# A change to a kernel

A Trainium2 kernel in raw Bass. Each change is traced through the code before it is run; then its result is given, and at the end why.

## The inputs

From the reference program:

~~~python
kernel_name = 'mk_adj_preln_d1_adj_r2_d83e45'
_drawn_inputs = setup_inputs
def setup_inputs(seed: int=0):
    np.random.seed(seed)
    _w = jnp.asarray
    def _rec_inputs():
        import jax
        import jax.numpy as jnp
        _gk = jax.random.key(seed)
        x = -0.0005207 + 1.001 * jax.random.normal(jax.random.fold_in(_gk, 1), (16, 512, 128), jnp.float32)
        _a = jax.random.bernoulli(jax.random.fold_in(_gk, 2), 0.015625, (16, 512, 512))
        _a = jnp.logical_or(_a, jnp.swapaxes(_a, -1, -2))
        _a = jnp.logical_or(_a, jnp.eye(512, dtype=bool))
        _af = _a.astype(jnp.float32)
        _af = _af * jax.random.uniform(jax.random.fold_in(_gk, 3), (16, 512, 512), jnp.float32, 0.05, 1)
        adj = _af
        return (x, adj)
    x, adj = _rec_inputs()
    def _L0_gnn_setup():
        import jax, jax.numpy as jnp
        import numpy as np
        B, N, F = (8, 512, 128)
        OUT, REL = (128, 16)
        NADJ = 7
        key = jax.random.key(seed)
        k0, k1, k2, k3, k4 = jax.random.split(key, 5)
        features = jax.random.normal(k0, (B, N, F), dtype=jnp.float32)
        A1 = jax.random.uniform(k1, (B, N, N), dtype=jnp.float32)
        A2 = jax.random.uniform(k2, (B, N, N), dtype=jnp.float32)
        W = jax.random.normal(k3, (NADJ, F + REL, OUT), dtype=jnp.float32) * 0.05
        W_edges = jnp.ones((NADJ, REL), dtype=jnp.float32)
        b = jax.random.uniform(k4, (N, OUT), dtype=jnp.float32, minval=-0.05, maxval=0.05)
        return {'features': features, 'A1': A1, 'A2': A2, 'W': W, 'W_edges': W_edges, 'b': b}
    _L0_gnn_all = _L0_gnn_setup()
    _L0_gnn_in = {k: v for k, v in _L0_gnn_all.items() if k in ('W', 'W_edges', 'b')}
    del _L0_gnn_all
    return {'x': x, 'adj': adj, 'L0_gnn_W': _L0_gnn_in['W'], 'L0_gnn_W_edges': _L0_gnn_in['W_edges'], 'L0_gnn_b': _L0_gnn_in['b']}
def setup_inputs(seed=0):
    import zlib
    import numpy as np
    out = dict(_drawn_inputs(seed))
    spreads = {'L0_gnn_W_edges': (1.0, 0.2)}
    factors = {'L0_gnn_b': 7.198}
    for name, (base, spread) in spreads.items():
        noise = np.random.default_rng([zlib.crc32(name.encode()), seed]).standard_normal(out[name].shape)
        drawn = base * np.exp(spread * noise) if base else spread * noise
        out[name] = jnp.asarray(drawn.astype(out[name].dtype))
    for name, factor in factors.items():
        out[name] = (out[name] * factor).astype(out[name].dtype)
    return out
~~~

## The kernel

This version passes the check below.

~~~python
from contextlib import ExitStack
import concourse.bass as bass
from concourse import mybir
ALU = mybir.AluOpType
ACT = mybir.ActivationFunctionType
F32 = mybir.dt.float32
F32R = mybir.dt.float32r
EPS = 1e-5
P = 128
H_RELS = (2, 5, 6)
AT_RELS = (3, 4)
A_RELS = (0, 1)
ORDER = H_RELS + AT_RELS + A_RELS
NPROD = len(ORDER)
NPB = 4
ORDER_A = A_RELS + AT_RELS
POOL_CHUNKS = 2
def gnn_kernel(nc: bass.Bass, x: bass.AP, xT: bass.AP, adj: bass.AP, adjT: bass.AP, W: bass.AP,
               W_edgesT: bass.AP, biasT: bass.AP, outT: bass.AP):
    B, N, F = x.shape
    R, FE, O = W.shape
    REL = FE - F
    C = N // P
    assert F == P and O == P and N == C * P and N <= 512 and R == NPROD and B % 2 == 0 and B >= 6
    x_dram = x.rearrange("b (c p) f -> b p c f", p=P)
    adj_dram = adj.rearrange("b (c p) m -> b p c m", p=P)
    adjT_dram = adjT.rearrange("b (c p) n -> b p c n", p=P)
    with ExitStack() as ctx:
        def sb(name, shape, dt=F32):
            return ctx.enter_context(nc.sbuf_tensor(name, shape, dt))
        def pair(name, shape, dt=F32):
            return [sb(f"{name}{i}", shape, dt) for i in range(2)]
        def bank(name):
            return ctx.enter_context(nc.psum_tensor(name, [P, 512], F32))
        def sem(name):
            return ctx.enter_context(nc.semaphore(name))
        x_sb = pair("x_sb", [P, C, F])
        xT_sb = pair("xT_sb", [P, N])
        adj_sb = pair("adj_sb", [P, C, N])
        adjT_sb = pair("adjT_sb", [P, C, N])
        norm = pair("norm", [P, C, F])
        h_hi = pair("h_hi", [P, C, F], F32R)
        h_lo = pair("h_lo", [P, C, F], F32R)
        hT_hi = pair("hT_hi", [P, N], F32R)
        hT_lo = pair("hT_lo", [P, N], F32R)
        a_hi = pair("a_hi", [P, C, N], F32R)
        a_lo = pair("a_lo", [P, C, N], F32R)
        aT_hi = pair("aT_hi", [P, C, N], F32R)
        aT_lo = pair("aT_lo", [P, C, N], F32R)
        x_bias = pair("x_bias", [P, N])
        sums = pair("sums", [P, 2, C])
        sum_parts = pair("sum_parts", [P, C, 2, 2, 2])
        sumsT = pair("sumsT", [8, N], F32R)
        best = pair("best", [P, N])
        o_sb = pair("o_sb", [P, N])
        stats = sb("stats", [P, C, 6])
        mean_var = sb("mean_var", [P, C, 2])
        var_eps = sb("var_eps", [P, C])
        std = sb("std", [P, C])
        rstd = sb("rstd", [P, C])
        wait_carrier = sb("wait_carrier", [P, 1])
        gT_hi = sb("gT_hi", [P, N], F32R)
        gT_lo = sb("gT_lo", [P, N], F32R)
        g_hi = sb("g_hi", [P, N], F32R)
        g_lo = sb("g_lo", [P, N], F32R)
        ident = sb("ident", [P, P])
        w_sb = sb("w_sb", [P, R, O])
        w_hi = sb("w_hi", [P, R, O], F32R)
        w_lo = sb("w_lo", [P, R, O], F32R)
        w_rel = sb("w_rel", [REL, R, O])
        w_edge = sb("w_edge", [REL, R])
        bias_sb = sb("bias_sb", [P, N])
        c_col = sb("c_col", [P, R])
        c_hi = sb("c_hi", [P, R], F32R)
        c_lo = sb("c_lo", [P, R])
        c_parts = sb("c_parts", [P, 4, 2, 2, 2])
        c_rows = sb("c_rows", [8, 4, O], F32R)
        bank_gT = bank("bank_gT")
        bank_g = bank("bank_g")
        bank_h = bank("bank_h")
        bank_s = bank("bank_s")
        bank_p = [bank(f"bank_p{i}") for i in range(NPB)]
        x_in = [sem(f"x_in{i}") for i in range(2)]
        xT_in = [sem(f"xT_in{i}") for i in range(2)]
        adj_in = [sem(f"adj_in{i}") for i in range(2)]
        adjT_in = [sem(f"adjT_in{i}") for i in range(2)]
        stored = [sem(f"stored{i}") for i in range(2)]
        adj0_in = [sem(f"adj0_in{c}") for c in range(C)]
        wrel_in = sem("wrel_in")
        w_in = sem("w_in")
        bias_in = sem("bias_in")
        ident_zeroed = sem("ident_zeroed")
        ident_ready = sem("ident_ready")
        w_hi_ready = sem("w_hi_ready")
        w_lo_ready = sem("w_lo_ready")
        c_psum = sem("c_psum")
        c_step = sem("c_step")
        crow_psum = sem("crow_psum")
        crow_ready = sem("crow_ready")
        stats_done = sem("stats_done")
        aggr_done = sem("aggr_done")
        vareps_ready = sem("vareps_ready")
        std_ready = sem("std_ready")
        rstd_ready = sem("rstd_ready")
        norm_ready = sem("norm_ready")
        hhi_ready = sem("hhi_ready")
        hlo_ready = sem("hlo_ready")
        xb_ready = sem("xb_ready")
        ahi_ready = sem("ahi_ready")
        alo_ready = sem("alo_ready")
        aThi_ready = sem("aThi_ready")
        aTlo_pool = sem("aTlo_pool")
        aTlo_dve = sem("aTlo_dve")
        hT_psum = sem("hT_psum")
        hThi_ready = sem("hThi_ready")
        hTlo_ready = sem("hTlo_ready")
        sumhi_ready = sem("sumhi_ready")
        sumlo_ready = sem("sumlo_ready")
        sumsT_psum = sem("sumsT_psum")
        sumsT_ready = sem("sumsT_ready")
        gT_psum = sem("gT_psum")
        gThi_ready = sem("gThi_ready")
        gTlo_ready = sem("gTlo_ready")
        g_psum = sem("g_psum")
        ghi_ready = sem("ghi_ready")
        glo_ready = sem("glo_ready")
        prod_psum = sem("prod_psum")
        best_begun = sem("best_begun")
        best_done = sem("best_done")
        out_ready = sem("out_ready")
        NBEST = NPROD - 1
        DVE_CHUNKS = C - POOL_CHUNKS
        FIRST, LAST = 2, B - 2
        def landed(b, q, skipped=0):
            return (b - q) * 8 + 16 * (1 - skipped)
        def pipeline(engine_type, step):
            for b in range(FIRST):
                step(b, b % 2, b == 0, False)
            with nc.Fori(FIRST // 2, LAST // 2, engines=[engine_type], hint_back_edge=True) as two:
                for q in range(2):
                    step(two * 2 + q, q, False, False)
            for b in range(LAST, B):
                step(b, b % 2, False, b == B - 1)
        block = ctx.enter_context(nc.Block())
        @block.sync
        def _(sp):
            def load(b, q):
                sp.wait_ge(norm_ready, b - 1)
                sp.dma_start(x_sb[q][:, :, :], x_dram[b]).then_inc(x_in[q], 16)
                sp.wait_ge(alo_ready, (b - 1) * C)
                sp.dma_start(adj_sb[q][:, :, :], adj_dram[b]).then_inc(adj_in[q], 16)
                sp.wait_ge(aTlo_pool, (b - 1) * POOL_CHUNKS)
                sp.wait_ge(aTlo_dve, (b - 1) * DVE_CHUNKS)
                sp.dma_start(adjT_sb[q][:, :, :], adjT_dram[b]).then_inc(adjT_in[q], 16)
                sp.wait_ge(xb_ready, b - 1)
                sp.dma_start(xT_sb[q][:, :], xT[b]).then_inc(xT_in[q], 16)
            def store(b, q):
                sp.wait_ge(out_ready, b + 1)
                sp.dma_start(outT[b], o_sb[q][:, :]).then_inc(stored[q], 16)
            def step(b, q, first, last):
                if not (isinstance(b, int) and b + 2 >= B):
                    load(b + 2, q)
                if not first:
                    store(b - 1, 1 - q)
            sp.dma_start(x_sb[0][:, :, :], x_dram[0]).then_inc(x_in[0], 16)
            for c in range(C):
                sp.dma_start(adj_sb[0][:, c, :], adj_dram[0][:, c, :]).then_inc(adj0_in[c], 16)
            sp.dma_start(w_sb[:, :, :], W[:, :F, :].rearrange("r f o -> f r o")).then_inc(w_in, 16)
            sp.dma_start(w_edge[:, :], W_edgesT).then_inc(wrel_in, 16)
            sp.dma_start(w_rel[:, :, :], W[:, F:, :].rearrange("r d o -> d r o")).then_inc(wrel_in, 16)
            sp.dma_start(adjT_sb[0][:, :, :], adjT_dram[0]).then_inc(adjT_in[0], 16)
            sp.dma_start(xT_sb[0][:, :], xT[0]).then_inc(xT_in[0], 16)
            sp.dma_start(bias_sb[:, :], biasT).then_inc(bias_in, 16)
            sp.dma_start(x_sb[1][:, :, :], x_dram[1]).then_inc(x_in[1], 16)
            sp.dma_start(adj_sb[1][:, :, :], adj_dram[1]).then_inc(adj_in[1], 16)
            sp.dma_start(adjT_sb[1][:, :, :], adjT_dram[1]).then_inc(adjT_in[1], 16)
            sp.dma_start(xT_sb[1][:, :], xT[1]).then_inc(xT_in[1], 16)
            pipeline(mybir.EngineType.SP, step)
            store(B - 1, (B - 1) % 2)
            for q in range(2):
                sp.wait_ge(stored[q], 16 * (B // 2))
        @block.gpsimd
        def _(pool):
            def split_adj_lo(b, q, again):
                if again:
                    pool.wait_ge(gT_psum, b - 1)
                for c in range(C):
                    pool.wait_ge(ahi_ready, b * C + c + 1)
                    nc.gpsimd.tensor_tensor(a_lo[q][:, c, :], adj_sb[q][:, c, :], a_hi[q][:, c, :].bitcast(F32),
                                            ALU.subtract).then_inc(alo_ready, 1)
            def split_adjT_lo(b, q, again):
                if again:
                    pool.wait_ge(g_psum, b - 1)
                for c in range(POOL_CHUNKS):
                    pool.wait_ge(aThi_ready, b * C + c + 1)
                    nc.gpsimd.tensor_tensor(aT_lo[q][:, c, :], adjT_sb[q][:, c, :], aT_hi[q][:, c, :].bitcast(F32),
                                            ALU.subtract).then_inc(aTlo_pool, 1)
            def add_bias(b, q, again):
                pool.wait_ge(xT_in[q], landed(b, q))
                if again:
                    pool.wait_ge(out_ready, b - 1)
                nc.gpsimd.tensor_tensor(x_bias[q][:, :], xT_sb[q][:, :], bias_sb[:, :], ALU.add).then_inc(xb_ready, 1)
            def finish(b, q, again):
                pool.wait_ge(xb_ready, b + 1)
                if again:
                    pool.wait_ge(stored[q], landed(b, q, 1))
                pool.wait_ge(best_done, (b + 1) * NBEST)
                nc.gpsimd.tensor_tensor(o_sb[q][:, :], best[q][:, :], x_bias[q][:, :], ALU.add).then_inc(out_ready, 1)
            def step(b, q, first, last):
                nb, nq, again = b + 1, 1 - q, not first
                if not first:
                    finish(b - 1, nq, not (isinstance(b, int) and b <= 2))
                if not last:
                    split_adj_lo(nb, nq, again)
                    add_bias(nb, nq, again)
                    split_adjT_lo(nb, nq, again)
            nc.gpsimd.memset(ident[:, :], 0.0).then_inc(ident_zeroed, 1)
            pool.wait_ge(ident_zeroed, 1)
            nc.gpsimd.affine_select(out=ident[:, :], in_=ident[:, :], compare_op=ALU.not_equal, fill=1.0,
                                    base=0, pattern=[[-1, P]], channel_multiplier=1).then_inc(ident_ready, 1)
            split_adj_lo(0, 0, False)
            split_adjT_lo(0, 0, False)
            pool.wait_ge(bias_in, 16)
            add_bias(0, 0, False)
            pipeline(mybir.EngineType.Pool, step)
            finish(B - 1, (B - 1) % 2, True)
        @block.scalar
        def _(act):
            def std_of(b):
                act.wait_ge(vareps_ready, b + 1)
                nc.scalar.activation(std[:, :], var_eps[:, :], ACT.Sqrt).then_inc(std_ready, 1)
            def split_adj(b, q, chunks, again):
                for c in chunks:
                    if isinstance(b, int) and b == 0:
                        act.wait_ge(adj0_in[c], 16)
                    elif c == 0:
                        act.wait_ge(adj_in[q], landed(b, q, 1 - q))
                    if again and c == 0:
                        act.wait_ge(gT_psum, b - 1)
                        act.wait_ge(sumlo_ready, b - 1)
                    nc.scalar.activation(a_hi[q][:, c, :], adj_sb[q][:, c, :], ACT.Copy,
                                         accum_out=sums[q][:, 0, c:c + 1]).then_inc(ahi_ready, 1)
            def split_adjT(b, q, again):
                act.wait_ge(adjT_in[q], landed(b, q))
                if again:
                    act.wait_ge(g_psum, b - 1)
                for c in range(C):
                    nc.scalar.activation(aT_hi[q][:, c, :], adjT_sb[q][:, c, :], ACT.Copy,
                                         accum_out=sums[q][:, 1, c:c + 1]).then_inc(aThi_ready, 1)
            def split_h(b, q, again):
                act.wait_ge(norm_ready, b + 1)
                if again:
                    act.wait_ge(g_psum, b - 1)
                nc.scalar.activation(h_hi[q][:, :, :], norm[q][:, :, :], ACT.Relu).then_inc(hhi_ready, 1)
            def split_hT(b, q, again):
                act.wait_ge(hT_psum, b + 1)
                if again:
                    act.wait_ge(prod_psum, (b - 2) * NPROD + len(H_RELS))
                nc.scalar.activation(hT_hi[q][:, :], bank_h[:, 0:N], ACT.Relu).then_inc(hThi_ready, 1)
            def split_gT(b, first):
                act.wait_ge(gT_psum, b + 1)
                if not first:
                    act.wait_ge(prod_psum, b * NPROD - len(A_RELS))
                nc.scalar.activation(gT_hi[:, :], bank_gT[:, 0:N], ACT.Copy).then_inc(gThi_ready, 1)
            def split_g(b, first):
                act.wait_ge(g_psum, b + 1)
                if not first:
                    act.wait_ge(prod_psum, b * NPROD)
                nc.scalar.activation(g_hi[:, :], bank_g[:, 0:N], ACT.Copy).then_inc(ghi_ready, 1)
            def begin_best(b, q, again):
                r = ORDER[0]
                act.wait_ge(prod_psum, b * NPROD + 1)
                if again:
                    act.wait_ge(out_ready, b - 1)
                nc.scalar.activation(best[q][:, :], bank_p[0][:, 0:N], ACT.Identity,
                                     bias=c_col[:, r:r + 1]).then_inc(best_begun, 1)
            def copy_sumsT(b, q, again):
                act.wait_ge(sumsT_psum, b + 1)
                if again:
                    act.wait_ge(prod_psum, (b - 1) * NPROD)
                nc.scalar.activation(sumsT[q][:, :], bank_s[0:8, 0:N], ACT.Copy).then_inc(sumsT_ready, 1)
            def step(b, q, first, last):
                nb, nq, again = b + 1, 1 - q, not first
                if not last:
                    split_adj(nb, nq, range(0, 3), again)
                    std_of(nb)
                split_gT(b, first)
                if not last:
                    split_h(nb, nq, again)
                    split_adj(nb, nq, range(3, C), again)
                begin_best(b, q, not (isinstance(b, int) and b < 2))
                if not last:
                    split_adjT(nb, nq, again)
                split_g(b, first)
                if first:
                    copy_sumsT(0, 0, False)
                if not last:
                    split_hT(nb, nq, again)
                    copy_sumsT(nb, nq, again)
            std_of(0)
            split_adj(0, 0, range(0, 2), False)
            split_h(0, 0, False)
            split_adj(0, 0, range(2, C), False)
            act.wait_ge(w_in, 16)
            nc.scalar.activation(w_hi[:, :, :], w_sb[:, :, :], ACT.Copy).then_inc(w_hi_ready, 1)
            split_hT(0, 0, False)
            split_adjT(0, 0, False)
            act.wait_ge(c_step, 1)
            pipeline(mybir.EngineType.Activation, step)
        @block.vector
        def _(dve):
            def layernorm(b, q, again):
                dve.wait_ge(x_in[q], landed(b, q))
                for c in range(C):
                    last = nc.vector.bn_stats(stats[:, c, :], x_sb[q][:, c, :])
                last.then_inc(stats_done, 1)
                dve.wait_ge(stats_done, b + 1)
                nc.vector.memset(wait_carrier[:, :], 0.0)
                for c in range(C):
                    last = nc.vector.bn_aggr(mean_var[:, c, :], stats[:, c, :])
                last.then_inc(aggr_done, 1)
                dve.wait_ge(aggr_done, b + 1)
                nc.vector.tensor_scalar(var_eps[:, :], mean_var[:, :, 1], EPS, None, ALU.add).then_inc(vareps_ready, 1)
                dve.wait_ge(std_ready, b + 1)
                nc.vector.reciprocal(rstd[:, :], std[:, :]).then_inc(rstd_ready, 1)
                dve.wait_ge(rstd_ready, b + 1)
                if again:
                    dve.wait_ge(hT_psum, b - 1)
                    dve.wait_ge(hhi_ready, b - 1)
                for c in range(C):
                    last = nc.vector.tensor_scalar(norm[q][:, c, :], x_sb[q][:, c, :], mean_var[:, c, 0:1],
                                                   rstd[:, c:c + 1], ALU.subtract, ALU.mult)
                last.then_inc(norm_ready, 1)
            def split_h_lo(b, q):
                dve.wait_ge(hhi_ready, b + 1)
                nc.vector.scalar_tensor_tensor(out=h_lo[q][:, :, :], in0=norm[q][:, :, :], scalar=0.0,
                                               in1=h_hi[q][:, :, :].bitcast(F32), op0=ALU.max,
                                               op1=ALU.subtract).then_inc(hlo_ready, 1)
            def split_hT_lo(b, q):
                dve.wait_ge(hThi_ready, b + 1)
                nc.vector.scalar_tensor_tensor(out=hT_lo[q][:, :], in0=bank_h[:, 0:N], scalar=0.0,
                                               in1=hT_hi[q][:, :].bitcast(F32), op0=ALU.max,
                                               op1=ALU.subtract).then_inc(hTlo_ready, 1)
            def split_adjT_lo(b, q):
                for c in range(POOL_CHUNKS, C):
                    dve.wait_ge(aThi_ready, b * C + c + 1)
                    nc.vector.tensor_tensor(aT_lo[q][:, c, :], adjT_sb[q][:, c, :], aT_hi[q][:, c, :].bitcast(F32),
                                            ALU.subtract).then_inc(aTlo_dve, 1)
            def split_gT_lo(b):
                dve.wait_ge(gThi_ready, b + 1)
                nc.vector.tensor_tensor(gT_lo[:, :], bank_gT[:, 0:N], gT_hi[:, :].bitcast(F32),
                                        ALU.subtract).then_inc(gTlo_ready, 1)
            def split_g_lo(b):
                dve.wait_ge(ghi_ready, b + 1)
                nc.vector.tensor_tensor(g_lo[:, :], bank_g[:, 0:N], g_hi[:, :].bitcast(F32),
                                        ALU.subtract).then_inc(glo_ready, 1)
            def split_sums(b, q, again):
                dve.wait_ge(ahi_ready, (b + 1) * C)
                dve.wait_ge(aThi_ready, (b + 1) * C)
                if again:
                    dve.wait_ge(sumsT_psum, b - 1)
                parts = sum_parts[q]
                s = sums[q][:, :, :].rearrange("p d c -> p c d")
                for copy in range(2):
                    last = nc.vector.tensor_copy(parts[:, :, copy, :, 0].bitcast(F32R), s)
                last.then_inc(sumhi_ready, 1)
                dve.wait_ge(sumhi_ready, b + 1)
                for copy in range(2):
                    last = nc.vector.tensor_tensor(parts[:, :, copy, :, 1], s, parts[:, :, copy, :, 0],
                                                   ALU.subtract)
                last.then_inc(sumlo_ready, 1)
            def take_best(b, q, i):
                r = ORDER[i]
                if i == 1:
                    dve.wait_ge(best_begun, b + 1)
                else:
                    dve.wait_ge(best_done, b * NBEST + i - 1)
                dve.wait_ge(prod_psum, b * NPROD + i + 1)
                if r in H_RELS:
                    op = nc.vector.scalar_tensor_tensor(out=best[q][:, :], in0=bank_p[i % NPB][:, 0:N],
                                                        scalar=c_col[:, r:r + 1], in1=best[q][:, :],
                                                        op0=ALU.add, op1=ALU.max)
                else:
                    op = nc.vector.tensor_tensor(best[q][:, :], bank_p[i % NPB][:, 0:N], best[q][:, :], ALU.max)
                op.then_inc(best_done, 1)
            def step(b, q, first, last):
                nb, nq, again = b + 1, 1 - q, not first
                if not last:
                    layernorm(nb, nq, again)
                split_gT_lo(b)
                if not last:
                    split_h_lo(nb, nq)
                take_best(b, q, 1)
                take_best(b, q, 2)
                if not last:
                    split_adjT_lo(nb, nq)
                    split_sums(nb, nq, again)
                split_g_lo(b)
                if not last:
                    split_hT_lo(nb, nq)
                for i in range(3, NPROD):
                    take_best(b, q, i)
            layernorm(0, 0, False)
            split_h_lo(0, 0)
            nc.vector.memset(c_parts[:, :, :, :, :], 0.0)
            dve.wait_ge(c_psum, 1)
            nc.vector.tensor_copy(c_col[:, :], bank_g[:, 0:R]).then_inc(c_step, 1)
            dve.wait_ge(c_step, 1)
            nc.vector.tensor_copy(c_hi[:, :], c_col[:, :]).then_inc(c_step, 1)
            dve.wait_ge(c_step, 2)
            nc.vector.tensor_tensor(c_lo[:, :], c_col[:, :], c_hi[:, :].bitcast(F32), ALU.subtract).then_inc(c_step, 1)
            dve.wait_ge(c_step, 3)
            for d, rels in enumerate((A_RELS, AT_RELS)):
                for copy, part in enumerate((c_hi[:, :].bitcast(F32), c_lo[:, :])):
                    for s in range(2):
                        last = nc.vector.tensor_copy(c_parts[:, 2 * d:2 * d + 2, copy, d, s],
                                                     part[:, rels[0]:rels[0] + 2])
            last.then_inc(c_step, 1)
            dve.wait_ge(w_hi_ready, 1)
            nc.vector.tensor_tensor(w_lo[:, :, :], w_sb[:, :, :], w_hi[:, :, :].bitcast(F32),
                                    ALU.subtract).then_inc(w_lo_ready, 1)
            split_hT_lo(0, 0)
            dve.wait_ge(crow_psum, 1)
            nc.vector.tensor_copy(c_rows[:, :, :], bank_g[0:8, :].rearrange("k (r o) -> k r o", r=4)
                                  ).then_inc(crow_ready, 1)
            split_adjT_lo(0, 0)
            split_sums(0, 0, False)
            pipeline(mybir.EngineType.DVE, step)
        @block.tensor
        def _(pe):
            def transpose_h(b, q, first):
                pe.wait_ge(norm_ready, b + 1)
                if not first:
                    pe.wait_ge(hTlo_ready, b)
                for c in range(C):
                    last = nc.tensor.transpose(bank_h[:, c * P:(c + 1) * P], norm[q][:, c, :], ident[:, :])
                last.then_inc(hT_psum, 1)
            def transpose_sums(b, q, first):
                if not first:
                    pe.wait_ge(sumsT_ready, b)
                pe.wait_ge(sumlo_ready, b + 1)
                for c in range(C):
                    last = nc.tensor.transpose(bank_s[0:8, c * P:(c + 1) * P],
                                               sum_parts[q][:, c, :, :, :].rearrange("p a b c -> p (a b c)"),
                                               ident[:, :])
                last.then_inc(sumsT_psum, 1)
            def aggregate_T(b, q, first):
                pe.wait_ge(hlo_ready, b + 1)
                if not first:
                    pe.wait_ge(gTlo_ready, b)
                for c in range(C):
                    pe.wait_ge(ahi_ready, b * C + c + 1)
                    nc.tensor.matmul(bank_gT[:, 0:N], h_hi[q][:, c, :], a_hi[q][:, c, :], start=(c == 0), stop=False)
                    nc.tensor.matmul(bank_gT[:, 0:N], h_lo[q][:, c, :], a_hi[q][:, c, :], start=False, stop=False)
                for c in range(C):
                    pe.wait_ge(alo_ready, b * C + c + 1)
                    last = nc.tensor.matmul(bank_gT[:, 0:N], h_hi[q][:, c, :], a_lo[q][:, c, :],
                                            start=False, stop=(c == C - 1))
                last.then_inc(gT_psum, 1)
            def aggregate(b, q, first):
                if not first:
                    pe.wait_ge(glo_ready, b)
                for c in range(C):
                    pe.wait_ge(aThi_ready, b * C + c + 1)
                    nc.tensor.matmul(bank_g[:, 0:N], h_hi[q][:, c, :], aT_hi[q][:, c, :], start=(c == 0), stop=False)
                    nc.tensor.matmul(bank_g[:, 0:N], h_lo[q][:, c, :], aT_hi[q][:, c, :], start=False, stop=False)
                for c in range(C):
                    if c < POOL_CHUNKS:
                        pe.wait_ge(aTlo_pool, b * POOL_CHUNKS + c + 1)
                    else:
                        pe.wait_ge(aTlo_dve, b * DVE_CHUNKS + c - POOL_CHUNKS + 1)
                    last = nc.tensor.matmul(bank_g[:, 0:N], h_hi[q][:, c, :], aT_lo[q][:, c, :],
                                            start=False, stop=(c == C - 1))
                last.then_inc(g_psum, 1)
            def product(b, q, i, first):
                r = ORDER[i]
                dst = bank_p[i % NPB][:, 0:N]
                if i == NPB:
                    pe.wait_ge(best_begun, b + 1)
                elif i > NPB:
                    pe.wait_ge(best_done, b * NBEST + i - NPB)
                elif not first:
                    pe.wait_ge(best_done, b * NBEST)
                if r in H_RELS:
                    pe.wait_ge(hTlo_ready, b + 1)
                    hi, lo = hT_hi[q], hT_lo[q]
                elif r in AT_RELS:
                    pe.wait_ge(gTlo_ready, b + 1)
                    hi, lo = gT_hi, gT_lo
                else:
                    pe.wait_ge(glo_ready, b + 1)
                    hi, lo = g_hi, g_lo
                nc.tensor.matmul(dst, w_hi[:, r, :], hi[:, :], start=True, stop=False)
                nc.tensor.matmul(dst, w_lo[:, r, :], hi[:, :], start=False, stop=False)
                last = nc.tensor.matmul(dst, w_hi[:, r, :], lo[:, :], start=False, stop=(r in H_RELS))
                if r not in H_RELS:
                    pe.wait_ge(sumsT_ready, b + 1)
                    last = nc.tensor.matmul(dst, c_rows[:, ORDER_A.index(r), :], sumsT[q][:, :],
                                            start=False, stop=True)
                last.then_inc(prod_psum, 1)
            def step(b, q, first, last):
                nb, nq = b + 1, 1 - q
                aggregate_T(b, q, first)
                if first:
                    pe.wait_ge(w_lo_ready, 1)
                for i in range(3):
                    product(b, q, i, first)
                aggregate(b, q, first)
                if first:
                    transpose_sums(0, 0, True)
                if not last:
                    transpose_h(nb, nq, False)
                product(b, q, 3, first)
                product(b, q, 4, first)
                if not last:
                    transpose_sums(nb, nq, False)
                product(b, q, 5, first)
                product(b, q, 6, first)
            pe.wait_ge(ident_ready, 1)
            transpose_h(0, 0, True)
            pe.wait_ge(wrel_in, 32)
            for r in range(R):
                last = nc.tensor.matmul(bank_g[:, r:r + 1], w_rel[:, r, :], w_edge[:, r:r + 1], start=True, stop=True)
            last.then_inc(c_psum, 1)
            pe.wait_ge(c_step, 4)
            for k in range(4):
                last = nc.tensor.transpose(bank_g[0:8, k * P:(k + 1) * P],
                                           c_parts[:, k, :, :, :].rearrange("p a b c -> p (a b c)"), ident[:, :])
            last.then_inc(crow_psum, 1)
            pe.wait_ge(crow_ready, 1)
            pipeline(mybir.EngineType.PE, step)
def kernel(x, adj, L0_gnn_W, L0_gnn_W_edges, L0_gnn_b):
    import numpy as np
    import concourse.bacc as bacc
    from concourse.bass_utils import run_bass_kernel_spmd
    batch, nodes, features = x.shape
    given = {
        "x": np.ascontiguousarray(x),
        "xT": np.ascontiguousarray(np.transpose(x, (0, 2, 1))),
        "adj": np.ascontiguousarray(adj),
        "adjT": np.ascontiguousarray(np.transpose(adj, (0, 2, 1))),
        "W": np.ascontiguousarray(L0_gnn_W),
        "W_edgesT": np.ascontiguousarray(np.transpose(L0_gnn_W_edges)),
        "biasT": np.ascontiguousarray(np.transpose(L0_gnn_b)),
    }
    nc = bacc.Bacc("TRN2", target_bir_lowering=False, num_devices=1)
    arrays, args = {}, []
    for name, a in given.items():
        arrays[f"in_{name}_dram"] = a
        args.append(nc.dram_tensor(f"in_{name}_dram", a.shape, mybir.dt.from_np(a.dtype), kind="ExternalInput").ap())
    args.append(nc.dram_tensor("out_0_dram", (batch, features, nodes), F32, kind="ExternalOutput").ap())
    gnn_kernel(nc, *args)
    r = run_bass_kernel_spmd(nc, [arrays], core_ids=[0])
    return np.ascontiguousarray(np.transpose(r.results[0]["out_0_dram"], (0, 2, 1)))
~~~

## The check

Each version is built for the chip and then run in the instruction-level simulator with its race detector on. The run must end, and the outputs must be finite and agree with the reference within bounds. A version can fail by a data race, a semaphore race, a deadlock, NaN or inf, wrong values, a read of memory that it has not written, or a refusal by the build. The simulator fills memory that was never written with NaN and refuses most reads of bytes that still belong to an earlier tile.

## Change 1, to the kernel above

~~~diff
--- before.py
+++ after.py
@@ -14,7 +14,7 @@
 NPROD = len(ORDER)
 NPB = 4
 ORDER_A = A_RELS + AT_RELS
-POOL_CHUNKS = 2
+DVE_CHUNKS = 2
 def gnn_kernel(nc: bass.Bass, x: bass.AP, xT: bass.AP, adj: bass.AP, adjT: bass.AP, W: bass.AP,
                W_edgesT: bass.AP, biasT: bass.AP, outT: bass.AP):
     B, N, F = x.shape
@@ -38,7 +38,7 @@
         xT_sb = pair("xT_sb", [P, N])
         adj_sb = pair("adj_sb", [P, C, N])
         adjT_sb = pair("adjT_sb", [P, C, N])
-        norm = pair("norm", [P, C, F])
+        h = pair("h", [P, C, F])
         h_hi = pair("h_hi", [P, C, F], F32R)
         h_lo = pair("h_lo", [P, C, F], F32R)
         hT_hi = pair("hT_hi", [P, N], F32R)
@@ -49,8 +49,8 @@
         aT_lo = pair("aT_lo", [P, C, N], F32R)
         x_bias = pair("x_bias", [P, N])
         sums = pair("sums", [P, 2, C])
-        sum_parts = pair("sum_parts", [P, C, 2, 2, 2])
-        sumsT = pair("sumsT", [8, N], F32R)
+        sum_parts = pair("sum_parts", [P, C, P // 4, 2, 2], F32R)
+        sumsT = pair("sumsT", [P, N], F32R)
         best = pair("best", [P, N])
         o_sb = pair("o_sb", [P, N])
         stats = sb("stats", [P, C, 6])
@@ -58,12 +58,14 @@
         var_eps = sb("var_eps", [P, C])
         std = sb("std", [P, C])
         rstd = sb("rstd", [P, C])
+        shift = sb("shift", [P, C])
         wait_carrier = sb("wait_carrier", [P, 1])
         gT_hi = sb("gT_hi", [P, N], F32R)
         gT_lo = sb("gT_lo", [P, N], F32R)
         g_hi = sb("g_hi", [P, N], F32R)
         g_lo = sb("g_lo", [P, N], F32R)
         ident = sb("ident", [P, P])
+        ident_r = sb("ident_r", [P, P], F32R)
         w_sb = sb("w_sb", [P, R, O])
         w_hi = sb("w_hi", [P, R, O], F32R)
         w_lo = sb("w_lo", [P, R, O], F32R)
@@ -73,8 +75,8 @@
         c_col = sb("c_col", [P, R])
         c_hi = sb("c_hi", [P, R], F32R)
         c_lo = sb("c_lo", [P, R])
-        c_parts = sb("c_parts", [P, 4, 2, 2, 2])
-        c_rows = sb("c_rows", [8, 4, O], F32R)
+        c_parts = sb("c_parts", [P, 4, P // 4, 2, 2])
+        c_rows = sb("c_rows", [P, 4, O], F32R)
         bank_gT = bank("bank_gT")
         bank_g = bank("bank_g")
         bank_h = bank("bank_h")
@@ -102,7 +104,10 @@
         vareps_ready = sem("vareps_ready")
         std_ready = sem("std_ready")
         rstd_ready = sem("rstd_ready")
-        norm_ready = sem("norm_ready")
+        shift_ready = sem("shift_ready")
+        h_ready = sem("h_ready")
+        identr_ready = sem("identr_ready")
+        parts_zeroed = sem("parts_zeroed")
         hhi_ready = sem("hhi_ready")
         hlo_ready = sem("hlo_ready")
         xb_ready = sem("xb_ready")
@@ -129,7 +134,7 @@
         best_done = sem("best_done")
         out_ready = sem("out_ready")
         NBEST = NPROD - 1
-        DVE_CHUNKS = C - POOL_CHUNKS
+        POOL_CHUNKS = C - DVE_CHUNKS
         FIRST, LAST = 2, B - 2
         def landed(b, q, skipped=0):
             return (b - q) * 8 + 16 * (1 - skipped)
@@ -145,7 +150,7 @@
         @block.sync
         def _(sp):
             def load(b, q):
-                sp.wait_ge(norm_ready, b - 1)
+                sp.wait_ge(h_ready, b - 1)
                 sp.dma_start(x_sb[q][:, :, :], x_dram[b]).then_inc(x_in[q], 16)
                 sp.wait_ge(alo_ready, (b - 1) * C)
                 sp.dma_start(adj_sb[q][:, :, :], adj_dram[b]).then_inc(adj_in[q], 16)
@@ -163,11 +168,11 @@
                 if not first:
                     store(b - 1, 1 - q)
             sp.dma_start(x_sb[0][:, :, :], x_dram[0]).then_inc(x_in[0], 16)
+            sp.dma_start(w_edge[:, :], W_edgesT).then_inc(wrel_in, 16)
+            sp.dma_start(w_rel[:, :, :], W[:, F:, :].rearrange("r d o -> d r o")).then_inc(wrel_in, 16)
             for c in range(C):
                 sp.dma_start(adj_sb[0][:, c, :], adj_dram[0][:, c, :]).then_inc(adj0_in[c], 16)
             sp.dma_start(w_sb[:, :, :], W[:, :F, :].rearrange("r f o -> f r o")).then_inc(w_in, 16)
-            sp.dma_start(w_edge[:, :], W_edgesT).then_inc(wrel_in, 16)
-            sp.dma_start(w_rel[:, :, :], W[:, F:, :].rearrange("r d o -> d r o")).then_inc(wrel_in, 16)
             sp.dma_start(adjT_sb[0][:, :, :], adjT_dram[0]).then_inc(adjT_in[0], 16)
             sp.dma_start(xT_sb[0][:, :], xT[0]).then_inc(xT_in[0], 16)
             sp.dma_start(bias_sb[:, :], biasT).then_inc(bias_in, 16)
@@ -191,7 +196,7 @@
             def split_adjT_lo(b, q, again):
                 if again:
                     pool.wait_ge(g_psum, b - 1)
-                for c in range(POOL_CHUNKS):
+                for c in range(DVE_CHUNKS, C):
                     pool.wait_ge(aThi_ready, b * C + c + 1)
                     nc.gpsimd.tensor_tensor(aT_lo[q][:, c, :], adjT_sb[q][:, c, :], aT_hi[q][:, c, :].bitcast(F32),
                                             ALU.subtract).then_inc(aTlo_pool, 1)
@@ -223,7 +228,6 @@
             pool.wait_ge(bias_in, 16)
             add_bias(0, 0, False)
             pipeline(mybir.EngineType.Pool, step)
-            finish(B - 1, (B - 1) % 2, True)
         @block.scalar
         def _(act):
             def std_of(b):
@@ -240,23 +244,32 @@
                         act.wait_ge(sumlo_ready, b - 1)
                     nc.scalar.activation(a_hi[q][:, c, :], adj_sb[q][:, c, :], ACT.Copy,
                                          accum_out=sums[q][:, 0, c:c + 1]).then_inc(ahi_ready, 1)
-            def split_adjT(b, q, again):
-                act.wait_ge(adjT_in[q], landed(b, q))
-                if again:
-                    act.wait_ge(g_psum, b - 1)
-                for c in range(C):
+            def split_adjT(b, q, chunks, again):
+                for c in chunks:
+                    if c == 0:
+                        act.wait_ge(adjT_in[q], landed(b, q))
+                        if again:
+                            act.wait_ge(g_psum, b - 1)
                     nc.scalar.activation(aT_hi[q][:, c, :], adjT_sb[q][:, c, :], ACT.Copy,
                                          accum_out=sums[q][:, 1, c:c + 1]).then_inc(aThi_ready, 1)
-            def split_h(b, q, again):
-                act.wait_ge(norm_ready, b + 1)
+            def make_h(b, q, again):
+                act.wait_ge(shift_ready, b + 1)
+                if again:
+                    act.wait_ge(hT_psum, b - 1)
+                    act.wait_ge(hlo_ready, b - 1)
+                for c in range(C):
+                    last = nc.scalar.activation(h[q][:, c, :], x_sb[q][:, c, :], ACT.Relu,
+                                                bias=shift[:, c:c + 1], scale=rstd[:, c:c + 1])
+                last.then_inc(h_ready, 1)
+                act.wait_ge(h_ready, b + 1)
                 if again:
                     act.wait_ge(g_psum, b - 1)
-                nc.scalar.activation(h_hi[q][:, :, :], norm[q][:, :, :], ACT.Relu).then_inc(hhi_ready, 1)
+                nc.scalar.activation(h_hi[q][:, :, :], h[q][:, :, :], ACT.Copy).then_inc(hhi_ready, 1)
             def split_hT(b, q, again):
                 act.wait_ge(hT_psum, b + 1)
                 if again:
                     act.wait_ge(prod_psum, (b - 2) * NPROD + len(H_RELS))
-                nc.scalar.activation(hT_hi[q][:, :], bank_h[:, 0:N], ACT.Relu).then_inc(hThi_ready, 1)
+                nc.scalar.activation(hT_hi[q][:, :], bank_h[:, 0:N], ACT.Copy).then_inc(hThi_ready, 1)
             def split_gT(b, first):
                 act.wait_ge(gT_psum, b + 1)
                 if not first:
@@ -278,19 +291,18 @@
                 act.wait_ge(sumsT_psum, b + 1)
                 if again:
                     act.wait_ge(prod_psum, (b - 1) * NPROD)
-                nc.scalar.activation(sumsT[q][:, :], bank_s[0:8, 0:N], ACT.Copy).then_inc(sumsT_ready, 1)
+                nc.scalar.activation(sumsT[q][:, :], bank_s[:, 0:N], ACT.Copy).then_inc(sumsT_ready, 1)
             def step(b, q, first, last):
                 nb, nq, again = b + 1, 1 - q, not first
                 if not last:
-                    split_adj(nb, nq, range(0, 3), again)
+                    split_adj(nb, nq, range(C), again)
+                    split_adjT(nb, nq, range(0, 2), again)
                     std_of(nb)
                 split_gT(b, first)
-                if not last:
-                    split_h(nb, nq, again)
-                    split_adj(nb, nq, range(3, C), again)
                 begin_best(b, q, not (isinstance(b, int) and b < 2))
                 if not last:
-                    split_adjT(nb, nq, again)
+                    make_h(nb, nq, again)
+                    split_adjT(nb, nq, range(2, C), again)
                 split_g(b, first)
                 if first:
                     copy_sumsT(0, 0, False)
@@ -298,18 +310,18 @@
                     split_hT(nb, nq, again)
                     copy_sumsT(nb, nq, again)
             std_of(0)
-            split_adj(0, 0, range(0, 2), False)
-            split_h(0, 0, False)
-            split_adj(0, 0, range(2, C), False)
+            split_adj(0, 0, range(0, 1), False)
+            make_h(0, 0, False)
+            split_adj(0, 0, range(1, C), False)
+            split_hT(0, 0, False)
             act.wait_ge(w_in, 16)
             nc.scalar.activation(w_hi[:, :, :], w_sb[:, :, :], ACT.Copy).then_inc(w_hi_ready, 1)
-            split_hT(0, 0, False)
-            split_adjT(0, 0, False)
+            split_adjT(0, 0, range(C), False)
             act.wait_ge(c_step, 1)
             pipeline(mybir.EngineType.Activation, step)
         @block.vector
         def _(dve):
-            def layernorm(b, q, again):
+            def variance(b, q):
                 dve.wait_ge(x_in[q], landed(b, q))
                 for c in range(C):
                     last = nc.vector.bn_stats(stats[:, c, :], x_sb[q][:, c, :])
@@ -321,28 +333,24 @@
                 last.then_inc(aggr_done, 1)
                 dve.wait_ge(aggr_done, b + 1)
                 nc.vector.tensor_scalar(var_eps[:, :], mean_var[:, :, 1], EPS, None, ALU.add).then_inc(vareps_ready, 1)
+            def scale_and_shift(b, first):
                 dve.wait_ge(std_ready, b + 1)
+                if not first:
+                    dve.wait_ge(h_ready, b)
                 nc.vector.reciprocal(rstd[:, :], std[:, :]).then_inc(rstd_ready, 1)
                 dve.wait_ge(rstd_ready, b + 1)
-                if again:
-                    dve.wait_ge(hT_psum, b - 1)
-                    dve.wait_ge(hhi_ready, b - 1)
-                for c in range(C):
-                    last = nc.vector.tensor_scalar(norm[q][:, c, :], x_sb[q][:, c, :], mean_var[:, c, 0:1],
-                                                   rstd[:, c:c + 1], ALU.subtract, ALU.mult)
-                last.then_inc(norm_ready, 1)
+                nc.vector.scalar_tensor_tensor(out=shift[:, :], in0=mean_var[:, :, 0], scalar=-1.0, in1=rstd[:, :],
+                                               op0=ALU.mult, op1=ALU.mult).then_inc(shift_ready, 1)
             def split_h_lo(b, q):
                 dve.wait_ge(hhi_ready, b + 1)
-                nc.vector.scalar_tensor_tensor(out=h_lo[q][:, :, :], in0=norm[q][:, :, :], scalar=0.0,
-                                               in1=h_hi[q][:, :, :].bitcast(F32), op0=ALU.max,
-                                               op1=ALU.subtract).then_inc(hlo_ready, 1)
+                nc.vector.tensor_tensor(h_lo[q][:, :, :], h[q][:, :, :], h_hi[q][:, :, :].bitcast(F32),
+                                        ALU.subtract).then_inc(hlo_ready, 1)
             def split_hT_lo(b, q):
                 dve.wait_ge(hThi_ready, b + 1)
-                nc.vector.scalar_tensor_tensor(out=hT_lo[q][:, :], in0=bank_h[:, 0:N], scalar=0.0,
-                                               in1=hT_hi[q][:, :].bitcast(F32), op0=ALU.max,
-                                               op1=ALU.subtract).then_inc(hTlo_ready, 1)
+                nc.vector.tensor_tensor(hT_lo[q][:, :], bank_h[:, 0:N], hT_hi[q][:, :].bitcast(F32),
+                                        ALU.subtract).then_inc(hTlo_ready, 1)
             def split_adjT_lo(b, q):
-                for c in range(POOL_CHUNKS, C):
+                for c in range(DVE_CHUNKS):
                     dve.wait_ge(aThi_ready, b * C + c + 1)
                     nc.vector.tensor_tensor(aT_lo[q][:, c, :], adjT_sb[q][:, c, :], aT_hi[q][:, c, :].bitcast(F32),
                                             ALU.subtract).then_inc(aTlo_dve, 1)
@@ -362,11 +370,11 @@
                 parts = sum_parts[q]
                 s = sums[q][:, :, :].rearrange("p d c -> p c d")
                 for copy in range(2):
-                    last = nc.vector.tensor_copy(parts[:, :, copy, :, 0].bitcast(F32R), s)
+                    last = nc.vector.tensor_copy(parts[:, :, copy, :, 0], s)
                 last.then_inc(sumhi_ready, 1)
                 dve.wait_ge(sumhi_ready, b + 1)
                 for copy in range(2):
-                    last = nc.vector.tensor_tensor(parts[:, :, copy, :, 1], s, parts[:, :, copy, :, 0],
+                    last = nc.vector.tensor_tensor(parts[:, :, copy, :, 1], s, parts[:, :, copy, :, 0].bitcast(F32),
                                                    ALU.subtract)
                 last.then_inc(sumlo_ready, 1)
             def take_best(b, q, i):
@@ -386,27 +394,33 @@
             def step(b, q, first, last):
                 nb, nq, again = b + 1, 1 - q, not first
                 if not last:
-                    layernorm(nb, nq, again)
+                    variance(nb, nq)
+                    split_adjT_lo(nb, nq)
+                    scale_and_shift(nb, False)
                 split_gT_lo(b)
-                if not last:
-                    split_h_lo(nb, nq)
                 take_best(b, q, 1)
                 take_best(b, q, 2)
                 if not last:
-                    split_adjT_lo(nb, nq)
+                    split_h_lo(nb, nq)
                     split_sums(nb, nq, again)
                 split_g_lo(b)
                 if not last:
                     split_hT_lo(nb, nq)
                 for i in range(3, NPROD):
                     take_best(b, q, i)
-            layernorm(0, 0, False)
-            split_h_lo(0, 0)
             nc.vector.memset(c_parts[:, :, :, :, :], 0.0)
+            for q in range(2):
+                last = nc.vector.memset(sum_parts[q][:, :, :, :, :].bitcast(F32), 0.0)
+            last.then_inc(parts_zeroed, 1)
+            dve.wait_ge(ident_ready, 1)
+            nc.vector.tensor_copy(ident_r[:, :], ident[:, :]).then_inc(identr_ready, 1)
+            variance(0, 0)
+            scale_and_shift(0, True)
             dve.wait_ge(c_psum, 1)
             nc.vector.tensor_copy(c_col[:, :], bank_g[:, 0:R]).then_inc(c_step, 1)
             dve.wait_ge(c_step, 1)
             nc.vector.tensor_copy(c_hi[:, :], c_col[:, :]).then_inc(c_step, 1)
+            split_h_lo(0, 0)
             dve.wait_ge(c_step, 2)
             nc.vector.tensor_tensor(c_lo[:, :], c_col[:, :], c_hi[:, :].bitcast(F32), ALU.subtract).then_inc(c_step, 1)
             dve.wait_ge(c_step, 3)
@@ -416,33 +430,38 @@
                         last = nc.vector.tensor_copy(c_parts[:, 2 * d:2 * d + 2, copy, d, s],
                                                      part[:, rels[0]:rels[0] + 2])
             last.then_inc(c_step, 1)
+            split_hT_lo(0, 0)
             dve.wait_ge(w_hi_ready, 1)
             nc.vector.tensor_tensor(w_lo[:, :, :], w_sb[:, :, :], w_hi[:, :, :].bitcast(F32),
                                     ALU.subtract).then_inc(w_lo_ready, 1)
-            split_hT_lo(0, 0)
             dve.wait_ge(crow_psum, 1)
-            nc.vector.tensor_copy(c_rows[:, :, :], bank_g[0:8, :].rearrange("k (r o) -> k r o", r=4)
+            nc.vector.tensor_copy(c_rows[:, :, :], bank_g[:, :].rearrange("k (r o) -> k r o", r=4)
                                   ).then_inc(crow_ready, 1)
             split_adjT_lo(0, 0)
             split_sums(0, 0, False)
             pipeline(mybir.EngineType.DVE, step)
+            dve.wait_ge(xb_ready, B)
+            dve.wait_ge(stored[(B - 1) % 2], landed(B - 1, (B - 1) % 2, 1))
+            dve.wait_ge(best_done, B * NBEST)
+            nc.vector.tensor_tensor(o_sb[(B - 1) % 2][:, :], best[(B - 1) % 2][:, :], x_bias[(B - 1) % 2][:, :],
+                                    ALU.add).then_inc(out_ready, 1)
         @block.tensor
         def _(pe):
             def transpose_h(b, q, first):
-                pe.wait_ge(norm_ready, b + 1)
+                pe.wait_ge(h_ready, b + 1)
                 if not first:
                     pe.wait_ge(hTlo_ready, b)
                 for c in range(C):
-                    last = nc.tensor.transpose(bank_h[:, c * P:(c + 1) * P], norm[q][:, c, :], ident[:, :])
+                    last = nc.tensor.transpose(bank_h[:, c * P:(c + 1) * P], h[q][:, c, :], ident[:, :])
                 last.then_inc(hT_psum, 1)
             def transpose_sums(b, q, first):
                 if not first:
                     pe.wait_ge(sumsT_ready, b)
                 pe.wait_ge(sumlo_ready, b + 1)
                 for c in range(C):
-                    last = nc.tensor.transpose(bank_s[0:8, c * P:(c + 1) * P],
-                                               sum_parts[q][:, c, :, :, :].rearrange("p a b c -> p (a b c)"),
-                                               ident[:, :])
+                    last = nc.tensor.matmul(bank_s[:, c * P:(c + 1) * P],
+                                            sum_parts[q][:, c, :, :, :].rearrange("p a b c -> p (a b c)"),
+                                            ident_r[:, :], start=True, stop=True)
                 last.then_inc(sumsT_psum, 1)
             def aggregate_T(b, q, first):
                 pe.wait_ge(hlo_ready, b + 1)
@@ -465,10 +484,10 @@
                     nc.tensor.matmul(bank_g[:, 0:N], h_hi[q][:, c, :], aT_hi[q][:, c, :], start=(c == 0), stop=False)
                     nc.tensor.matmul(bank_g[:, 0:N], h_lo[q][:, c, :], aT_hi[q][:, c, :], start=False, stop=False)
                 for c in range(C):
-                    if c < POOL_CHUNKS:
-                        pe.wait_ge(aTlo_pool, b * POOL_CHUNKS + c + 1)
+                    if c < DVE_CHUNKS:
+                        pe.wait_ge(aTlo_dve, b * DVE_CHUNKS + c + 1)
                     else:
-                        pe.wait_ge(aTlo_dve, b * DVE_CHUNKS + c - POOL_CHUNKS + 1)
+                        pe.wait_ge(aTlo_pool, b * POOL_CHUNKS + c - DVE_CHUNKS + 1)
                     last = nc.tensor.matmul(bank_g[:, 0:N], h_hi[q][:, c, :], aT_lo[q][:, c, :],
                                             start=False, stop=(c == C - 1))
                 last.then_inc(g_psum, 1)
@@ -502,11 +521,20 @@
                 nb, nq = b + 1, 1 - q
                 aggregate_T(b, q, first)
                 if first:
+                    pe.wait_ge(c_step, 4)
+                    for k in range(4):
+                        turn = nc.tensor.transpose(bank_g[:, k * P:(k + 1) * P],
+                                                   c_parts[:, k, :, :, :].rearrange("p a b c -> p (a b c)"),
+                                                   ident[:, :])
+                    turn.then_inc(crow_psum, 1)
                     pe.wait_ge(w_lo_ready, 1)
                 for i in range(3):
                     product(b, q, i, first)
+                if first:
+                    pe.wait_ge(crow_ready, 1)
                 aggregate(b, q, first)
                 if first:
+                    pe.wait_ge(identr_ready, 1)
                     transpose_sums(0, 0, True)
                 if not last:
                     transpose_h(nb, nq, False)
@@ -517,17 +545,11 @@
                 product(b, q, 5, first)
                 product(b, q, 6, first)
             pe.wait_ge(ident_ready, 1)
-            transpose_h(0, 0, True)
             pe.wait_ge(wrel_in, 32)
             for r in range(R):
                 last = nc.tensor.matmul(bank_g[:, r:r + 1], w_rel[:, r, :], w_edge[:, r:r + 1], start=True, stop=True)
             last.then_inc(c_psum, 1)
-            pe.wait_ge(c_step, 4)
-            for k in range(4):
-                last = nc.tensor.transpose(bank_g[0:8, k * P:(k + 1) * P],
-                                           c_parts[:, k, :, :, :].rearrange("p a b c -> p (a b c)"), ident[:, :])
-            last.then_inc(crow_psum, 1)
-            pe.wait_ge(crow_ready, 1)
+            transpose_h(0, 0, True)
             pipeline(mybir.EngineType.PE, step)
 def kernel(x, adj, L0_gnn_W, L0_gnn_W_edges, L0_gnn_b):
     import numpy as np
~~~

### Trace

1. The hunks, in order.
- `POOL_CHUNKS = 2` becomes `DVE_CHUNKS = 2`, with `POOL_CHUNKS = C - DVE_CHUNKS`, which is 2.
- `norm` becomes `h`. `sum_parts` is [P, C, 32, 2, 2] F32R, `sumsT` [P, N], `c_parts` 128 wide, `c_rows` [P, 4, O]. `shift` and `ident_r` are new.
- Semaphores: `shift_ready`, `h_ready`, `identr_ready`, `parts_zeroed` are added and `norm_ready` is removed.
- SP: loads wait on `h_ready`, and the w_edge and w_rel loads move earlier.
- Pool: takes chunks 2 and 3 of `aT_lo`, and the trailing `finish(B - 1, ...)` is removed.
- ACT: `make_h` replaces `split_h`, `split_adjT` is split by chunks, and `copy_sumsT` copies all partitions.
- DVE: `variance` and `scale_and_shift` replace `layernorm`; memsets and an `ident_r` copy are added; the final `o_sb` add now runs here.
- PE: sums are transposed by an F32R matmul, and the c transposes move inside step 0.

2. Chunk split. DVE does `range(DVE_CHUNKS)`, which is 0 and 1, and Pool does 2 and 3. PE waits `aTlo_dve` at b*2+c+1 for c<2 and `aTlo_pool` at b*2+c-1 for c=2,3, so b*2+1 and b*2+2. SP's load waits (b-1)*2 on each, which covers batch b-2. The counts agree.

3. Space. The growth is about 4096 (sum_parts) + 2048 (c_parts) + 512 (ident_r) bytes per partition. The large buffers total about 177 KB of the roughly 208 KiB usable, far from the limit.

4. h chain, prologue. DVE runs `variance(0, 0)` and ACT's `std_of(0)` answers it. `scale_and_shift(0, True)` waits for std and rstd, then writes shift. ACT waits `shift_ready` 1, writes h and increments `h_ready`. It waits for 1, then writes h_hi. PE's `transpose_h(0)` waits `h_ready` 1. DVE copies c_col after `c_psum`, so PE reaches transpose_h. `split_h_lo(0)` waits `hhi_ready`, which ACT supplies without needing DVE again.

5. Does the moved c transpose deadlock? PE's aggregate_T(0) needs hlo, ahi and alo, all available. It then waits `c_step` 4; DVE reaches 4 before `split_hT_lo`. PE turns into bank_g and increments `crow_psum`. DVE waits for hThi (ACT, after hT_psum 1), then w_hi, then increments w_lo, then waits `crow_psum`. PE waits `w_lo_ready` only after issuing the transposes. There is no cycle. The four transposes fill bank_g columns 0 to 511 on 128 partitions before the whole-bank read. `pe.wait_ge(crow_ready, 1)` precedes the aggregate that overwrites the bank.

6. Middle trip, b=5, nb=6. ACT: split_adj(6) needs gT_psum 5 and sumlo 5; split_adjT chunks 0,1 need g_psum 5; then std_of(6). DVE: variance(6) comes first, so vareps arrives. Then aT_lo chunks 0,1 are fed by ACT before it blocks on vareps. scale_and_shift waits `h_ready` 6, protecting rstd and shift from batch 5's ACT reads. split_gT, begin_best, then take_best 1 and 2 need only prod 1 to 3. make_h(6) waits hT_psum 5 and hlo 5: the old readers of h[0] were batch 4. g_psum 5 frees h_hi and h_lo. split_h_lo and split_sums follow on DVE. PE's aggregate(5) uses chunks made in the previous trip, then transpose_h(6) gets h_ready 7. No cycle appears.

7. Reuse of x_sb: `sp.wait_ge(h_ready, b - 1)` covers ACT's read of batch b-2, and bn_stats of that batch precedes shift. std: ACT writes it after vareps(nb), which DVE issues after reciprocal(b). mean_var: its last reader, the shift instruction, precedes the bn_stats that increments `stats_done`, for which DVE waits before bn_aggr; PE and ACT never read it.

8. Operands of the sums. Copies 0 and 1 hold values, copies 2 to 31 hold the zeros of the memset. Nobody waits on `parts_zeroed`. PE reads after `sumlo_ready`, which comes from later instructions on the same in-order queue, with several semaphore waits between memset and copy. Each matmul is `start=True, stop=True`, clearing bits of the bank but not data, so the four column blocks stand. The rows (copy, d, s) pair as before; the other 120 rows multiply zero by zero. The memset writes F32 bits under an F32R tensor; whether the build wants a rounded producer for those bytes, the Trainium skill does not say. The value zero is exact in either case.

9. Numerics: relu(x*rstd + (-mean*rstd)) is the same quantity, and positive rstd keeps the relu placement valid. `ident_r` is written after `ident_ready` and read after `identr_ready`.

10. Who increments `out_ready` now? Pool's `finish(b - 1, ...)` runs in steps 1 to 15, giving 15 increments for batches 0 to 14. The sixteenth comes from DVE: `ALU.add).then_inc(out_ready, 1)`. SP's `store(b, q)` waits `out_ready` ≥ b+1, so store(14) waits 15 and store(15) waits 16. The question is whether DVE's increment can arrive before Pool's fifteenth.

11. DVE's waits: `xb_ready` 16, `stored[1]` at landed(15, 1, 1) = 112, and `best_done` 96. xb_ready 16 is Pool's add_bias(15) in step 14, issued before finish(14) in step 15. stored[1]=112 means stores of 1, 3, ..., 13; store(13) needs only out_ready 14. best_done 96 is DVE's own, fed by PE and by ACT's begin_best(15), which waits `out_ready` 14. Step 15 has `last` true, so nothing else from Pool is consumed: aT_lo(15) belongs to Pool's step 14, before finish(14).

12. So Pool's finish(14) has no path to DVE's last add. If Pool lags, out_ready can be 14 from Pool plus 1 from DVE, making 15. SP's wait for store(14) then passes and the DMA reads `o_sb[0]`, which finish(14) has not written. In the other direction, SP's wait for 15 is not ordered before DVE's increment either: DVE waits on stored[1], while store(14) posts to stored[0]. Timing usually favours Pool, since DVE still has six take_best operations, but no wait enforces it. Before the change all sixteen increments came from one queue.

13. Other uses of out_ready: begin_best(15) at 14 precedes DVE's add through best_begun, and add_bias waits go no higher than that. The o_sb[1], best[1] and x_bias[1] accesses of the DVE add are ordered by its three waits.

14. Weighing: the prologue, the steady trips, shapes and space close. The fault left is `out_ready`, incremented by Pool and DVE with no order, against SP's wait for B-1. A race detector that tracks which increments can meet a wait should report it. Lesser risks are the F32 memset under F32R at the build, and a detector that judges only the schedule met. The forecast is a semaphore race.

Verdict before the run: it fails with a semaphore race (chance of passing: 17 in 100).

### Result

The version failed with a semaphore race.

~~~text
SemaphoreRace: DVE (I-1064) increments semaphore 158:out_ready from 15 to 16 and is not ordered after SP (I-162)'s wait for it >= 15, which can be met by Pool (I-339) (incremented it to 15) and also by this update: on hardware the wait may pass after either.
~~~

## Trying a fix

Steps 10 to 12 found this fault: I-1064 is DVE's trailing `o_sb` add, I-162 is likely SP's `store(14)` wait for `out_ready` at 15, and I-339 likely Pool's `finish(14)`. A DVE wait for 15 before that add supplies the missing order.

~~~diff
--- before.py
+++ after.py
@@ -442,4 +442,5 @@
             pipeline(mybir.EngineType.DVE, step)
             dve.wait_ge(xb_ready, B)
+            dve.wait_ge(out_ready, B - 1)
             dve.wait_ge(stored[(B - 1) % 2], landed(B - 1, (B - 1) % 2, 1))
             dve.wait_ge(best_done, B * NBEST)
~~~

DVE's increment to 16 now follows Pool's fifteenth, so it is ordered after every increment that SP's wait for 15 counts. Pool's `finish(14)` needs `best_done` 90 and `stored[0]` 112, neither of which depends on DVE's last add, so no cycle forms. Earlier `out_ready` waits stay ordered, and no memory is added. The remaining risk is a second fault, such as wrong values, that the semaphore report hid. Chance of passing: 92 in 100.

The patched version passed the check.

The run confirms that the race on `out_ready` is gone and that the rest of the program passes; the patched version was not run on a chip. The patch cures the fault: `dve.wait_ge(out_ready, B - 1)` makes 15 mean that `finish(14)` completed. It gives up the overlap that the change allowed between `finish(14)` on Pool and DVE's last add.

## Why change 1 failed

For a wait for at least a count, an increment that the wait did not count is safe when it is ordered after the wait, or after the increments that the wait counted. The message shows the race when neither holds. Before the change, `finish(B - 1, (B - 1) % 2, True)` followed `finish(14)` on Pool's queue, which gave the second order.

A chip can be harmed (not run): if Pool lags, the DMA of batch 14 reads `o_sb[0]` before it is written and stores old data. The Trainium skill's architecture page says the engines run in parallel and synchronize only through semaphores.

The trace in hindsight. Steps 10 to 12 decided it, and they hold. Recounted: landed(15, 1, 1) = 14 * 8 = 112, seven stores of 16; 16 * 6 = 96; 120 zero rows are 30 copies of 4; the large buffers come to 177152 bytes.

Three reasons in the trace are wrong. Step 4 says PE reaches `transpose_h` because DVE copies c_col; between its start and that call PE waits only for `ident_ready` and `wrel_in`, so the copy plays no part. Step 6 says that split_gT, begin_best and take_best 1 and 2 need only prod 1 to 3; `split_gT(5)` also waits for `gT_psum` 6, `begin_best(5)` for `out_ready` 4, and take_best 1 for `best_begun` 6. Step 9 rests the place of the relu on a positive rstd; the relu is taken after the scale and the shift, as it was before the change, so the sign of rstd plays no part.

The patched version keeps the F32 memset under the F32R `sum_parts`, so step 8's doubt about the build is settled: it is accepted. The doubt in step 14, that the detector might judge only the schedule met, is settled too: Pool had reached 15 first, yet the race was reported.

To carry over. When the last trip of a counted stage moves to another engine but keeps the stage's semaphore, check whether the new increment can stand in for the old engine's last one at every earlier wait, here the wait one below the final count.
